# A change to a kernel

A Trainium2 kernel in Tile for eight cores. Each change is traced through the code before it is run; then its result is given, and at the end why.

## The inputs

From the reference program:

~~~python
kernel_name = 'mk_macaron_d1_jaxref_r8_36e828'
~~~

The reference program's inputs, by name, type and shape, before any split over the cores:

~~~text
L0_attn_x: bfloat16 [4, 1024, 128]
L0_attn_W_qkv: bfloat16 [128, 128]
L0_attn_W_o: bfloat16 [128, 128]
L0_ffn_ln_g: bfloat16 [128]
L0_ffn_ln_b: bfloat16 [128]
L0_ffn_router_w: bfloat16 [128, 8]
L0_ffn_eg: bfloat16 [8, 128]
L0_ffn_eb: bfloat16 [8, 128]
L0_ffn_W1: bfloat16 [8, 128, 512]
L0_ffn_b1: bfloat16 [8, 512]
L0_ffn_W2: bfloat16 [8, 128, 512]
L0_ffn_b2: bfloat16 [8, 512]
L0_ffn_Wo: bfloat16 [8, 512, 128]
L0_ffn_bo: bfloat16 [8, 128]
~~~

## The kernel

This version passes the check below.

~~~python
import concourse.bass as bass
import concourse.tile as tile
from concourse import mybir
from concourse.dve_ops import TENSOR_ADD_SAT, TENSOR_MUL_SAT
from concourse.libnrt import (
    PhysicalAddress,
    get_dma_mask_from_physical,
    logical_to_physical_core_id,
)
from concourse.kernels.custom_comms.operand import DstId, remote_transfer
A = mybir.ActivationFunctionType
OP = mybir.AluOpType
F32 = mybir.dt.float32
F32R = mybir.dt.float32r
BF = mybir.dt.bfloat16
F16 = mybir.dt.float16
EPS = 1e-5
NE = 8
G8 = [list(range(8))]
ISQ = 1.0 / 8.0**0.5
def input_shard_spec():
    return {
        "L0_attn_x": (("core_a", "core_b"), "hbm", None),
        "L0_attn_W_qkv": ("hbm", None),
    }
def send(tc, cc, sem, target, src, slot, neng, only=None):
    for arm in tc.SwitchCoreId([mybir.EngineType.Pool], n=512):
        rank = arm.logical % 8
        tgt = target(rank)
        if tgt is None:
            continue
        dst = logical_to_physical_core_id(arm.logical - rank + tgt, arm.node_id_4, trn_type="TRN2")
        pa = PhysicalAddress.from_phys(dst)
        mask = get_dma_mask_from_physical(arm.pa.phys, dst)
        engines = [e for e in range(16) if mask >> e & 1]
        engines = engines[(rank * neng) % len(engines):][:neng] if neng < len(engines) else engines
        cc.remote_dma_fused(
            [
                remote_transfer(
                    dst_ids=[DstId(rid=pa.rid, pnc=pa.pnc)],
                    dma_engine_mask=sum(1 << e for e in engines),
                    remote_sem=sem.sem,
                    src=src,
                    dst=slot(rank),
                )
            ]
        )
def kernel(tc, ins, outs):
    nc = tc.nc
    x_in, w_qkv, w_o = ins["L0_attn_x"], ins["L0_attn_W_qkv"], ins["L0_attn_W_o"]
    g_in, b_in, r_in = ins["L0_ffn_ln_g"], ins["L0_ffn_ln_b"], ins["L0_ffn_router_w"]
    eg_in, eb_in = ins["L0_ffn_eg"], ins["L0_ffn_eb"]
    w1_in, b1_in, w2_in, b2_in = ins["L0_ffn_W1"], ins["L0_ffn_b1"], ins["L0_ffn_W2"], ins["L0_ffn_b2"]
    wo_in, bo_in = ins["L0_ffn_Wo"], ins["L0_ffn_bo"]
    out = outs[0]
    with tc.sbuf_pool(name="const", bufs=1) as cp:
        def ct(shape, dt, name):
            return cp.tile(shape, dt, name=name)
        xb = ct([128, 4, 128], BF, "xb")
        nc.sync.dma_start(out=xb[:], in_=x_in[0].rearrange("(p c) d -> p c d", c=4))
        gb = ct([128, 2, 128], BF, "gb")
        nc.scalar.dma_start(out=gb[:, 0, :], in_=g_in[:].partition_broadcast(128))
        nc.scalar.dma_start(out=gb[:, 1, :], in_=b_in[:].partition_broadcast(128))
        stage = ct([88, 128], BF, "stage")
        nc.sync.dma_start(out=stage[64:72, :], in_=eg_in[:, :])
        nc.sync.dma_start(out=stage[72:80, :], in_=eb_in[:, :])
        nc.scalar.dma_start(out=stage[32:64, :], in_=b2_in.rearrange("e (c h) -> (e c) h", h=128))
        nc.sync.dma_start(out=stage[0:32, :], in_=b1_in.rearrange("e (c h) -> (e c) h", h=128))
        rt = ct([128, NE], BF, "rt")
        nc.scalar.dma_start(out=rt[:], in_=r_in[:, :])
        nc.sync.dma_start(out=stage[80:88, :], in_=bo_in[:, :])
        b1row = ct([128, NE * 4, 128], BF, "b1row")
        nc.vector.memset(b1row[:], 0.0)
        nc.scalar.dma_start(out=b1row[0:1], in_=b1_in.rearrange("(o e) (c h) -> o (e c) h", o=1, h=128))
        mhalf = ct([128, 4], F32, "mhalf")
        nc.vector.memset(mhalf[:], -0.5)
        warm = ct([128, 1], F32, "warm")
        nc.vector.memset(warm[:], 0.0)
        nc.scalar.activation(warm[:], warm[:], A.Silu)
        ident = ct([128, 128], F32, "ident")
        nc.vector.memset(ident[:], 0.0)
        nc.gpsimd.affine_select(out=ident[:], in_=ident[:], compare_op=OP.not_equal, fill=1.0, base=0, pattern=[[-1, 128]], channel_multiplier=1)
        identb = ct([128, 128], BF, "identb")
        nc.vector.tensor_copy(identb[:], ident[:])
        identh = ct([128, 128], F16, "identh")
        nc.vector.tensor_copy(identh[:], ident[:])
        identr = ct([128, 128], F32R, "identr")
        nc.vector.tensor_copy(identr[:], ident[:])
        ones = ct([128, 512], BF, "ones")
        nc.vector.memset(ones[:], 1.0)
        lim = ct([128, 2], F32, "lim")
        nc.vector.memset(lim[:, 0:1], 1e4)
        nc.vector.memset(lim[:, 1:2], -1e4)
        hmask = ct([128, 2], F32, "hmask")
        nc.vector.memset(hmask[:], 0.0)
        for k in range(4):
            nc.vector.memset(hmask[32 * k : 32 * k + 32, k % 2 : k % 2 + 1], 1.0)
        neg20 = ct([128, 1], F32, "neg20")
        nc.vector.memset(neg20[:], -20.0)
        gbf = ct([128, 2, 128], F32, "gbf")
        nc.vector.tensor_copy(gbf[:], gb[:])
        rtf = ct([128, NE], F32, "rtf")
        nc.vector.tensor_copy(rtf[:], rt[:])
        x0 = ct([128, 4, 128], F32, "x0")
        nc.vector.tensor_copy(x0[:], xb[:])
        b2c = ct([128, 32], F32, "b2c")
        b2r = ct([128, 32], F32, "b2r")
        ege = ct([128, 24], F32, "ege")
        gdram = {t: nc.dram_tensor("gates" + t, [NE, 4, 128], F32) for t in "12"}
        with tc.psum_pool(name="ps0", bufs=1) as pp:
            st = pp.tile([128, 88], BF, name="st")
            nc.tensor.transpose(st[:], stage[:], identb[0:88, 0:88])
            nc.vector.tensor_copy(ege[:], st[:, 64:88])
            nc.vector.tensor_copy(b2r[:], st[:, 32:64])
            nc.vector.tensor_scalar(b2c[:], st[:, 32:64], 20.0, None, op0=OP.add)
        def stats(wp, src, tag):
            mv = wp.tile([128, 4, 2], F32, name="mv" + tag)
            for c in range(4):
                bs = wp.tile([128, 6], F32, name=f"bs{c}")
                nc.vector.bn_stats(bs[:], src[:, c, :])
                nc.vector.bn_aggr(mv[:, c, :], bs[:])
            return mv
        def rstd(wp, mv, s1, s2, tag):
            v = wp.tile([128, 4], F32, name="v" + tag)
            nc.vector.tensor_scalar(v[:], mv[:, :, 1], s1, s2, op0=OP.mult, op1=OP.add)
            r = wp.tile([128, 4], F32, name="r" + tag)
            nc.gpsimd.tensor_tensor(r[:], v[:], mhalf[:], op=OP.pow)
            return r
        def normalize(dst, src, mv, r):
            for c in range(4):
                nc.vector.tensor_scalar(dst[:, c, :], src[:, c, :], mv[:, c, 0:1], r[:, c : c + 1], op0=OP.subtract, op1=OP.mult)
        def load_weights(lo, hi):
            for e in range(lo, hi):
                nc.gpsimd.dma_start(out=w2[:, e, :], in_=w2_in[e])
                nc.gpsimd.dma_start(out=w1[:, e, :], in_=w1_in[e])
                nc.gpsimd.dma_start(out=wo[:, e], in_=wo_in[e].rearrange("(c h) d -> h c d", h=128))
        def ffn(xsrc, acc, tag):
            with tc.sbuf_pool(name="f" + tag, bufs=1) as wp, tc.sbuf_pool(name="fw" + tag, bufs=3) as hp, tc.sbuf_pool(name="fy" + tag, bufs=4) as yp_:
                xeT = [wp.tile([128, 512], F32R, name=f"xe{e}") for e in range(NE)]
                G = wp.tile([128, NE, 512], F32, name="G")
                accT = wp.tile([128, 512], F32, name="accT")
                if tag == "1":
                    load_weights(0, 1)
                with tc.psum_pool(name="pr" + tag, bufs=1) as pp:
                    mv = stats(wp, xsrc, "a")
                    r = rstd(wp, mv, 1.0 + EPS, EPS * EPS, "a")
                    xf = wp.tile([128, 4, 128], F32, name="xf")
                    xc = wp.tile([128, 4, 128], F32, name="xc")
                    for c in range(4):
                        nc.vector.scalar_tensor_tensor(xc[:, c, :], xsrc[:, c, :], mv[:, c, 0:1], gbf[:, 0, :], op0=OP.subtract, op1=OP.mult)
                    for c in range(4):
                        nc.vector.scalar_tensor_tensor(xf[:, c, :], xc[:, c, :], r[:, c : c + 1], gbf[:, 1, :], op0=OP.mult, op1=OP.add)
                    mv2 = stats(wp, xf, "b")
                    r2 = rstd(wp, mv2, 1.0, EPS, "b")
                    if tag == "1":
                        load_weights(1, NE)
                    z = wp.tile([128, 4, 128], F32, name="z")
                    normalize(z, xf, mv2, r2)
                    zps = pp.tile([128, 512], F32, name="zps")
                    xps = pp.tile([128, 512], F32, name="xps")
                    for c in range(4):
                        nc.tensor.transpose(xps[:, c * 128 : c * 128 + 128], xf[:, c, :], ident[:])
                    for c in range(4):
                        nc.tensor.transpose(zps[:, c * 128 : c * 128 + 128], z[:, c, :], ident[:])
                    nc.vector.tensor_scalar(xeT[0][:], zps[:], ege[:, 0:1], ege[:, 8:9], op0=OP.mult, op1=OP.add)
                    xT = wp.tile([128, 4, 128], F32, name="xT")
                    nc.scalar.copy(xT[:], xps[:].rearrange("p (c t) -> p c t", c=4))
                    zT = wp.tile([128, 512], F32, name="zT")
                    nc.scalar.copy(zT[:], zps[:])
                    for e in range(1, NE):
                        nc.gpsimd.tensor_scalar(xeT[e][:], zT[:], ege[:, e : e + 1], ege[:, 8 + e : 9 + e], op0=OP.mult, op1=OP.add)
                    lps = pp.tile([128, 4, NE], F32, name="lps")
                    for c in range(4):
                        nc.tensor.matmul(lps[:, c, :], xT[:, c, :], rtf[:], start=True, stop=True)
                    lg = wp.tile([128, 4, NE], F32, name="lg")
                    nc.vector.tensor_copy(lg[:], lps[:])
                    top = wp.tile([128, 4, 8], F32, name="top")
                    for c in range(4):
                        nc.vector.max(top[:, c, :], lg[:, c, :])
                    d = wp.tile([128, 4], F32, name="d")
                    nc.vector.tensor_tensor(d[:], top[:, :, 0], top[:, :, 1], op=OP.subtract)
                    t = wp.tile([128, 4, 1], F32, name="t")
                    nc.scalar.activation(t[:, :, 0], d[:], A.Tanh, scale=0.5)
                    g2 = wp.tile([128, 4, 1], F32, name="g2")
                    nc.vector.tensor_scalar(g2[:], t[:], -0.25, 0.25, op0=OP.mult, op1=OP.add)
                    t2 = wp.tile([128, 4, 1], F32, name="t2")
                    nc.vector.tensor_scalar(t2[:], t[:], 0.5, None, op0=OP.mult)
                    a1 = wp.tile([128, 4, NE], F32, name="a1")
                    nc.vector.tensor_tensor(a1[:], lg[:], top[:, :, 1:2].to_broadcast([128, 4, NE]), op=OP.is_ge)
                    nc.vector.tensor_tensor(a1[:], a1[:], g2[:].to_broadcast([128, 4, NE]), op=OP.mult)
                    gate = wp.tile([128, NE, 4], F32, name="gate")
                    gv = gate[:].rearrange("p e c -> p c e")
                    nc.vector.tensor_tensor(gv, lg[:], top[:, :, 0:1].to_broadcast([128, 4, NE]), op=OP.is_ge)
                    nc.vector.tensor_tensor(gv, gv, t2[:].to_broadcast([128, 4, NE]), op=OP.mult)
                    nc.vector.tensor_tensor(gv, gv, a1[:], op=OP.add)
                    gT = pp.tile([32, 128], F32, name="gT")
                    nc.tensor.transpose(gT[:], gate[:].rearrange("p e c -> p (e c)"), ident[:])
                    gS = wp.tile([32, 128], F32, name="gS")
                    nc.vector.tensor_copy(gS[:], gT[:])
                    nc.sync.dma_start(out=gdram[tag].rearrange("e c p -> (e c) p"), in_=gS[:])
                    for e in range(NE):
                        nc.sync.dma_start(out=G[:, e], in_=gdram[tag][e].rearrange("c p -> (c p)").partition_broadcast(128))
                with tc.psum_pool(name="ph" + tag, bufs=3) as pp, tc.psum_pool(name="py" + tag, bufs=2) as py:
                    for e in range(NE):
                        hs = []
                        for j in range(2):
                            p2 = pp.tile([128, 2, 512], F32, name="ph")
                            p1 = pp.tile([128, 2, 512], F32, name="ph")
                            for k in range(2):
                                c = 2 * j + k
                                nc.tensor.matmul(p2[:, k, :], w2[:, e, c * 128 : c * 128 + 128], xeT[e][:], start=True, stop=True)
                            for k in range(2):
                                c = 2 * j + k
                                nc.tensor.matmul(p1[:, k, :], b1row[:, e * 4 + c, :], ones[:], start=True, stop=False)
                                nc.tensor.matmul(p1[:, k, :], w1[:, e, c * 128 : c * 128 + 128], xeT[e][:], start=False, stop=True)
                            u = hp.tile([128, 2, 512], F32, name="u")
                            s = hp.tile([128, 2, 512], F32, name="s")
                            h = hp.tile([128, 2, 512], F32R, name="h")
                            i = e * 4 + 2 * j
                            if False:
                                nc.vector.custom_op(TENSOR_ADD_SAT, out=u[:], in0=p2[:], in1=b2r[:, i : i + 2].unsqueeze(2).to_broadcast([128, 2, 512]), s0=20.0, s1=-20.0)
                                nc.scalar.activation(s[:], u[:], A.Silu)
                                nc.vector.custom_op(TENSOR_MUL_SAT, out=h[:], in0=s[:], in1=p1[:], s0=1e4, s1=-1e4)
                            else:
                                for k in range(2):
                                    nc.scalar.activation(u[:, k, :], p2[:, k, :], A.Relu, bias=b2c[:, i + k : i + k + 1])
                                nc.scalar.activation(s[:], u[:], A.Silu, bias=neg20[:])
                                v = hp.tile([128, 2, 512], F32, name="v")
                                nc.vector.scalar_tensor_tensor(v[:], s[:], 20.0, p1[:], op0=OP.min, op1=OP.mult)
                                nc.vector.tensor_scalar(h[:], v[:], 1e4, -1e4, op0=OP.min, op1=OP.max)
                            hs.append(h)
                        yp = py.tile([128, 512], F32, name="yp")
                        for c in range(4):
                            nc.tensor.matmul(yp[:], wo[:, e, c, :], hs[c // 2][:, c % 2, :], start=(c == 0), stop=(c == 3))
                        yc = yp_.tile([128, 512], F32, name="yc")
                        nc.vector.custom_op(TENSOR_ADD_SAT, out=yc[:], in0=yp[:], in1=ege[:, 16 + e : 17 + e].to_broadcast([128, 512]), s0=1e4, s1=-1e4)
                        eng = nc.vector if e == NE - 1 else nc.gpsimd
                        dst = accT if e == 0 else yc
                        eng.tensor_tensor(dst[:], yc[:], G[:, e], op=OP.mult)
                        if e:
                            eng.tensor_tensor(accT[:], accT[:], yc[:], op=OP.add)
                    xp = py.tile([128, 4, 128], F32, name="yp")
                    for c in range(4):
                        nc.tensor.transpose(xp[:, c, :], accT[:, c * 128 : c * 128 + 128], ident[:])
                    for c in range(4):
                        nc.vector.tensor_tensor(acc[:, c, :], xp[:, c, :], xsrc[:, c, :], op=OP.add)
        w1 = ct([128, NE, 512], F32R, "w1")
        w2 = ct([128, NE, 512], F32R, "w2")
        wo = ct([128, NE, 4, 128], F32R, "wo")
        every = ct([128, 8, 512], BF, "every")
        x1 = ct([128, 4, 128], F32, "x1")
        ffn(x0, x1, "1")
        wq = ct([64, 128], BF, "wq")
        nc.sync.dma_start(out=wq[:], in_=w_qkv[:, :])
        half = nc.sync.partition_id() % 2
        wot = ct([128, 2, 64], BF, "wot")
        nc.sync.dma_start(out=wot[:, 0, :], in_=w_o[:, bass.ds(half * 64, 64)])
        nc.sync.dma_start(out=wot[:, 1, :], in_=w_o[:, bass.ds(64 - half * 64, 64)])
        nc.gpsimd.memset(every[:], 0.0)
        x2 = ct([128, 4, 128], F32, "x2")
        wqT = ct([128, 64], BF, "wqT")
        wqp = ct([128, 2, 4, 32], BF, "wqp")
        wotT = ct([128, 128], BF, "wotT")
        nc.vector.memset(wqp[:], 0.0)
        with tc.psum_pool(name="psw", bufs=1) as pp:
            t1 = pp.tile([128, 64], BF, name="t1")
            nc.tensor.transpose(t1[:], wq[:], identb[0:64, 0:64])
            nc.vector.tensor_copy(wqT[:], t1[:])
            nc.vector.tensor_copy(wqp[:, :, :, 0:8].rearrange("p g k f -> p (g k) f"), wqT[:].rearrange("p (h f) -> p h f", f=8))
            t2 = pp.tile([128, 128], BF, name="t2")
            nc.tensor.transpose(t2[:], wot[:].rearrange("p a f -> p (a f)"), identb[:])
            nc.vector.tensor_copy(wotT[:], t2[:])
        with tc.sbuf_pool(name="att", bufs=1) as ap, tc.sbuf_pool(name="ep", bufs=1) as ep, tc.sbuf_pool(name="fin", bufs=2) as fp:
            mv = stats(ap, x1, "q")
            r = rstd(ap, mv, 1.0, EPS, "q")
            n1 = ap.tile([128, 4, 128], F16, name="n1")
            normalize(n1, x1, mv, r)
            nc.scalar.activation(warm[:], x1[:, 0, 0:1], A.Exp, scale=0.0)
            nT = ap.tile([128, 512], F16, name="nT")
            nTo = ap.tile([128, 512], F16, name="nTo")
            with tc.psum_pool(name="pn", bufs=1) as pp:
                nps = pp.tile([128, 512], F16, name="nps")
                for c in range(4):
                    nc.tensor.transpose(nps[:, c * 128 : c * 128 + 128], n1[:, c, :], identh[:])
                nc.vector.tensor_copy(nT[:], nps[:])
            with tc.collective(replica_groups=G8, shared_outs=[nTo[:]], sems=1, alternate_barrier_sems=True) as cc:
                send(tc, cc, cc.sems[0], lambda r: r ^ 1, nT[:], lambda r: nTo[:], 16)
                cc.wait_inc(cc.sems[0], 16, acquire=[nTo[:]])
            qT = [[ap.tile([128, 512], F16, name=f"qT{g}{hf}") for hf in range(2)] for g in range(2)]
            qz = [[ap.tile([128, 2, 512], F16, name=f"qz{g}{hf}") for hf in range(2)] for g in range(2)]
            va = [ap.tile([128, 4, 8, 32], F16, name=f"va{hf}") for hf in range(2)]
            at = ap.tile([128, 2, 4, 64], F16, name="at")
            ato = ap.tile([128, 4, 64], F16, name="ato")
            nc.gpsimd.memset(va[0][:], 1.0)
            nc.gpsimd.memset(va[1][:], 1.0)
            with tc.psum_pool(name="pS", bufs=2) as pS, tc.psum_pool(name="pT", bufs=1) as pT, tc.psum_pool(name="pO", bufs=1) as pO:
                def project_q(hf, nt, g):
                    qp = pT.tile([128, 2, 512], F32, name="T")
                    nc.tensor.matmul(qp[:, 0], wqp[:, g].rearrange("p k f -> p (k f)"), nt[:], start=True, stop=True)
                    nc.vector.tensor_copy(qT[g][hf][:], qp[:, 0])
                    nc.scalar.activation(qz[g][hf][:, 0, :], qp[:, 0], A.Copy, scale=hmask[:, 0:1])
                    nc.vector.tensor_scalar(qz[g][hf][:, 1, :], qT[g][hf][:], hmask[:, 1:2], None, op0=OP.mult)
                def project_v(hf, nt):
                    vpt = pT.tile([128, 2, 512], F32, name="T")
                    vp = vpt[:, 0, 0:256].rearrange("p (c f) -> p c f", c=4)
                    for c in range(4):
                        nc.tensor.matmul(vp[:, c, :], nt[:, c * 128 : c * 128 + 128], wqT[:], start=True, stop=True)
                    nc.vector.tensor_copy(va[hf][:, :, :, 0:8], vp[:].rearrange("p c (h f) -> p c h f", f=8))
                def unit(g, E, i, lo, hi, kp):
                    hj = lo // 512
                    S = pS.tile([128, 2, 512], F32, name="S")
                    for k in range(2):
                        nc.tensor.matmul(
                            S[:, k, 0 : hi - lo],
                            qz[g][i // 4][64 * k : 64 * k + 64, kp, 128 * (i % 4) : 128 * (i % 4) + 128],
                            qT[g][hj][64 * k : 64 * k + 64, lo - 512 * hj : hi - 512 * hj],
                            start=True,
                            stop=True,
                            tile_position=(64 * k, 0),
                        )
                    nc.scalar.activation(E[i // 2][hj][:, i % 2, kp::2, lo - 512 * hj : hi - 512 * hj], S[:, :, 0 : hi - lo], A.Exp, scale=ISQ)
                def flip(E, i, jp):
                    js = [jj for jj in (2 * jp, 2 * jp + 1) if jj > i]
                    if not js:
                        return
                    T = pT.tile([128, 2, 16, 64], BF, name="T")
                    nb = 4 * len(js)
                    for b in range(nb):
                        jj, k = js[b // 4], b % 4
                        for r in range(2):
                            nc.tensor.transpose(
                                T[:, r, b, :],
                                E[i // 2][jj // 4][64 * r : 64 * r + 64, i % 2, k, 128 * (jj % 4) : 128 * (jj % 4) + 128],
                                identb[64 * r : 64 * r + 64, 64 * r : 64 * r + 64],
                                tile_position=(64 * r, 0),
                            )
                    p0 = js[0] % 2
                    nc.vector.tensor_copy(
                        E[jp][i // 4][:, p0:2, :, 128 * (i % 4) : 128 * (i % 4) + 128].rearrange("p j k (r q) -> p (j k) r q", r=2),
                        T[:, :, 0:nb, :].rearrange("p r b q -> p b r q"),
                    )
                def av(g, E, O, i, nh, first, last):
                    for k in range(4):
                        nc.tensor.matmul(
                            O[32 * k : 32 * k + 32, :],
                            va[i // 4][:, i % 4, 4 * g + k, :],
                            E[i // 2][nh][:, i % 2, k, :],
                            start=first,
                            stop=last,
                            tile_position=(0, 32 * k),
                            skip_group_check=True,
                        )
                def finish1(g, O):
                    Os = fp.tile([128, 512], F32, name="Os")
                    nc.vector.tensor_copy(Os[:], O[:])
                    return Os
                def finish2(g, Os, nh):
                    D = pT.tile([128, 8, 4, 32], F32, name="T")
                    for c in range(4):
                        nc.tensor.transpose(D[:, c].rearrange("p k f -> p (k f)"), Os[:, 128 * c : 128 * c + 128], ident[:])
                    rc = fp.tile([128, 4, 4, 1], F32, name="rc")
                    nc.vector.reciprocal(rc[:], D[:, 0:4, :, 8:9])
                    nc.vector.tensor_tensor(
                        at[:, nh, :, 32 * g : 32 * g + 32].rearrange("p c (k f) -> p c k f", f=8),
                        D[:, 0:4, :, 0:8],
                        rc[:].to_broadcast([128, 4, 4, 8]),
                        op=OP.mult,
                    )
                HI = range(4, 8)
                TA = [(i, 128 * i, 512) for i in range(4)]
                TB = [(i, 512, 1024) for i in range(4)]
                TC = [(i, 128 * i, 1024) for i in range(4, 8)]
                Es, Os_ = {}, {}
                def tiles(g):
                    if g not in Es:
                        Es[g] = [[ep.tile([128, 2, 4, 512], BF, name=f"E{i}_{h}") for h in range(2)] for i in range(4)]
                        Os_[g] = [None, None]
                    return Es[g]
                def do_av(g, i, nh, first, last):
                    if first:
                        Os_[g][nh] = pO.tile([128, 512], F32, name=f"O{nh}")
                    av(g, Es[g], Os_[g][nh], i, nh, first, last)
                    if last:
                        Os_[g][nh] = finish1(g, Os_[g][nh])
                def do_f2(g, nh):
                    finish2(g, Os_[g][nh], nh)
                    if (g, nh) == (1, 1):
                        with tc.collective(replica_groups=G8, shared_outs=[ato[:]], sems=1, alternate_barrier_sems=True) as cc:
                            send(tc, cc, cc.sems[0], lambda r: r ^ 1, at[:, 1].rearrange("p c f -> p (c f)"), lambda r: ato[:].rearrange("p c f -> p (c f)"), 16)
                            cc.wait_inc(cc.sems[0], 16, acquire=[ato[:]])
                order = [(0, s, "A") for s in TA] + [(0, s, "B") for s in TB] + [(0, s, "C") for s in TC]
                order += [(1, s, "B") for s in TB] + [(1, s, "C") for s in TC] + [(1, s, "A") for s in TA]
                left = {(g, nh): 8 for g in range(2) for nh in range(2)}
                avq, f2q = [], []
                def push(n, g, i, nh):
                    k = left[g, nh]
                    left[g, nh] -= 1
                    avq.append((n, g, i, nh, k == 8, k == 1))
                def avstep(n, m):
                    while m and avq and avq[0][0] <= n:
                        _, g, i, nh, first, last = avq.pop(0)
                        do_av(g, i, nh, first, last)
                        if last:
                            f2q.append((n + 1, g, nh))
                        m -= 1
                def f2step(n):
                    while f2q and f2q[0][0] <= n:
                        do_f2(*f2q.pop(0)[1:])
                late = []
                def strip(n, g, i, lo, hi, kind):
                    E = tiles(g)
                    fl = [(E, i, jp) for jp in range(lo // 256, hi // 256) if 2 * jp + 1 > i]
                    unit(g, E, i, lo, hi, 0)
                    while late:
                        flip(*late.pop(0))
                    avstep(n, 2)
                    unit(g, E, i, lo, hi, 1)
                    return fl
                with tc.manual_schedule(engines={mybir.EngineType.PE}):
                    project_q(0, nT, 0)
                    flips = []
                    for n, (g, (i, lo, hi), kind) in enumerate(order):
                        if n == 1:
                            project_v(0, nT)
                        if n == 2:
                            project_q(0, nT, 1)
                        if n == 4:
                            project_q(1, nTo, 0)
                        if n == 5:
                            project_v(1, nTo)
                        if n == 7:
                            project_q(1, nTo, 1)
                        nxt = strip(n, g, i, lo, hi, kind)
                        if flips:
                            flip(*flips.pop(0))
                            late += flips
                        flips = nxt
                        f2step(n)
                        if len(avq) > 4:
                            avstep(n, 1)
                        push(n + 1, g, i, 0 if kind == "A" else 1)
                        if kind == "B" and i == 3:
                            for m in HI:
                                push(n + 3, g, m, 0)
                    n = len(order)
                    for f in late + flips:
                        flip(*f)
                    avstep(n + 9, 99)
                    f2step(n + 99)
            with tc.psum_pool(name="pz", bufs=1) as pp:
                af = ap.tile([128, 4, 128], F16, name="af")
                nc.vector.tensor_copy(af[:, :, 64:128], ato[:])
                nc.vector.tensor_copy(af[:, :, 0:64], at[:, 0])
                aps = pp.tile([128, 4, 128], F16, name="aps")
                for c in range(4):
                    nc.tensor.transpose(aps[:, c, :], af[:, c, :], identh[:])
                aT = ap.tile([128, 4, 128], F16, name="aT")
                nc.vector.tensor_copy(aT[:], aps[:])
                for c in range(4):
                    op = pp.tile([128, 128], F32, name=f"op{c}")
                    nc.tensor.matmul(op[:], aT[:, c, :], wotT[:], start=True, stop=True)
                    nc.vector.tensor_tensor(x2[:, c, :], op[:], x1[:, c, :], op=OP.add)
                nc.scalar.activation(warm[:], x2[:, 0, 0:1], A.Silu)
        res = ct([128, 4, 128], BF, "res")
        ffn(x2, res, "2")
        with tc.collective(replica_groups=G8, shared_outs=[every[:]], sems=1, alternate_barrier_sems=True) as cc:
            sem = cc.sems[0]
            for arm in tc.SwitchCoreId([mybir.EngineType.Pool], n=512):
                rank = arm.logical % 8
                dst = logical_to_physical_core_id(arm.logical - rank, arm.node_id_4, trn_type="TRN2")
                pa = PhysicalAddress.from_phys(dst)
                mask = get_dma_mask_from_physical(arm.pa.phys, dst)
                engines = [e for e in range(16) if mask >> e & 1][:8]
                cc.remote_dma_fused(
                    [
                        remote_transfer(
                            dst_ids=[DstId(rid=pa.rid, pnc=pa.pnc)],
                            dma_engine_mask=sum(1 << e for e in engines),
                            remote_sem=sem.sem,
                            src=res[:].rearrange("p c d -> p (c d)"),
                            dst=every[:, rank, :],
                        )
                    ]
                )
                if rank == 0:
                    cc.wait_inc(sem, 64, acquire=[every[:]])
        nc.sync.dma_start(out=out.rearrange("b (h p c) d -> p (b h) (c d)", h=2, p=128), in_=every[:])
~~~

## The check

Each version is built for the chip and then run in the instruction-level simulator with its race detector on. The run must end, and the outputs must be finite and agree with the reference within bounds. A version can fail by a data race, a semaphore race, a deadlock, NaN or inf, wrong values, a read of memory that it has not written, or a refusal by the build. The simulator fills memory that was never written with NaN and refuses most reads of bytes that still belong to an earlier tile. Tile gives a tile its slot at its first write; tiles of one tag take their slots in the order in which the code first writes them, while other ready work may be reordered; a deadlock over slots is found when the kernel is built. The race detector takes semaphore waits and drains, with what follows from them, as order. Queue order serves between TensorE's matmuls and transposes, except in the row-tile case below; on another engine it does not order a compute instruction's write after an earlier compute instruction's read, whatever the distance. It also counts as data races, when nothing orders them, two engines on one PSUM bank and 32-partition quadrant, reads included; two matmuls from different row tiles of one tiling mode into one bank and quadrant; and two Pool instructions in which different Q7 cores both read or both write the same 16 partitions, the cores being counted from each operand's start partition. A wait on an engine's compute instruction covers its earlier compute instructions. Most reads of SBUF or PSUM bytes last written under another tensor's name are refused, padding included.

## Change 1, to the kernel above

~~~diff
--- before.py
+++ after.py
@@ -295,14 +295,16 @@
             nc.gpsimd.memset(va[1][:], 1.0)
             with tc.psum_pool(name="pS", bufs=2) as pS, tc.psum_pool(name="pT", bufs=1) as pT, tc.psum_pool(name="pO", bufs=1) as pO:
                 def project_q(hf, nt, g):
-                    qp = pT.tile([128, 2, 512], F32, name="T")
-                    nc.tensor.matmul(qp[:, 0], wqp[:, g].rearrange("p k f -> p (k f)"), nt[:], start=True, stop=True)
-                    nc.vector.tensor_copy(qT[g][hf][:], qp[:, 0])
-                    nc.scalar.activation(qz[g][hf][:, 0, :], qp[:, 0], A.Copy, scale=hmask[:, 0:1])
+                    qp = pO.tile([128, 512], F32, name="O0")
+                    nc.tensor.matmul(qp[:], wqp[:, g].rearrange("p k f -> p (k f)"), nt[:], start=True, stop=True)
+                    nc.vector.tensor_copy(qT[g][hf][:], qp[:])
+                    if (hf, g) == (0, 0):
+                        nc.scalar.activation(qz[g][hf][:, 0, :], qp[:], A.Copy, scale=hmask[:, 0:1])
+                    else:
+                        nc.vector.tensor_scalar(qz[g][hf][:, 0, :], qT[g][hf][:], hmask[:, 0:1], None, op0=OP.mult)
                     nc.vector.tensor_scalar(qz[g][hf][:, 1, :], qT[g][hf][:], hmask[:, 1:2], None, op0=OP.mult)
                 def project_v(hf, nt):
-                    vpt = pT.tile([128, 2, 512], F32, name="T")
-                    vp = vpt[:, 0, 0:256].rearrange("p (c f) -> p c f", c=4)
+                    vp = pO.tile([128, 4, 64], F32, name="O1")
                     for c in range(4):
                         nc.tensor.matmul(vp[:, c, :], nt[:, c * 128 : c * 128 + 128], wqT[:], start=True, stop=True)
                     nc.vector.tensor_copy(va[hf][:, :, :, 0:8], vp[:].rearrange("p c (h f) -> p c h f", f=8))
@@ -319,26 +321,25 @@
                             tile_position=(64 * k, 0),
                         )
                     nc.scalar.activation(E[i // 2][hj][:, i % 2, kp::2, lo - 512 * hj : hi - 512 * hj], S[:, :, 0 : hi - lo], A.Exp, scale=ISQ)
-                def flip(E, i, jp):
-                    js = [jj for jj in (2 * jp, 2 * jp + 1) if jj > i]
-                    if not js:
-                        return
+                def flip(E, i, hj):
+                    js = [jj for jj in range(4 * hj, 4 * hj + 4) if jj > i]
                     T = pT.tile([128, 2, 16, 64], BF, name="T")
-                    nb = 4 * len(js)
-                    for b in range(nb):
+                    for b in range(4 * len(js)):
                         jj, k = js[b // 4], b % 4
                         for r in range(2):
                             nc.tensor.transpose(
                                 T[:, r, b, :],
-                                E[i // 2][jj // 4][64 * r : 64 * r + 64, i % 2, k, 128 * (jj % 4) : 128 * (jj % 4) + 128],
+                                E[i // 2][hj][64 * r : 64 * r + 64, i % 2, k, 128 * (jj % 4) : 128 * (jj % 4) + 128],
                                 identb[64 * r : 64 * r + 64, 64 * r : 64 * r + 64],
                                 tile_position=(64 * r, 0),
                             )
-                    p0 = js[0] % 2
-                    nc.vector.tensor_copy(
-                        E[jp][i // 4][:, p0:2, :, 128 * (i % 4) : 128 * (i % 4) + 128].rearrange("p j k (r q) -> p (j k) r q", r=2),
-                        T[:, :, 0:nb, :].rearrange("p r b q -> p b r q"),
-                    )
+                    for jp in sorted({jj // 2 for jj in js}):
+                        sub = [jj for jj in js if jj // 2 == jp]
+                        b0, nb, p0 = 4 * js.index(sub[0]), 4 * len(sub), sub[0] % 2
+                        nc.vector.tensor_copy(
+                            E[jp][i // 4][:, p0:2, :, 128 * (i % 4) : 128 * (i % 4) + 128].rearrange("p j k (r q) -> p (j k) r q", r=2),
+                            T[:, :, b0 : b0 + nb, :].rearrange("p r b q -> p b r q"),
+                        )
                 def av(g, E, O, i, nh, first, last):
                     for k in range(4):
                         nc.tensor.matmul(
@@ -369,7 +370,7 @@
                 HI = range(4, 8)
                 TA = [(i, 128 * i, 512) for i in range(4)]
                 TB = [(i, 512, 1024) for i in range(4)]
-                TC = [(i, 128 * i, 1024) for i in range(4, 8)]
+                TC = [(i, 128 * i, 1024) for i in HI]
                 Es, Os_ = {}, {}
                 def tiles(g):
                     if g not in Es:
@@ -406,44 +407,30 @@
                 def f2step(n):
                     while f2q and f2q[0][0] <= n:
                         do_f2(*f2q.pop(0)[1:])
-                late = []
-                def strip(n, g, i, lo, hi, kind):
-                    E = tiles(g)
-                    fl = [(E, i, jp) for jp in range(lo // 256, hi // 256) if 2 * jp + 1 > i]
-                    unit(g, E, i, lo, hi, 0)
-                    while late:
-                        flip(*late.pop(0))
-                    avstep(n, 2)
-                    unit(g, E, i, lo, hi, 1)
-                    return fl
+                proj = {0: (project_v, 0, nT), 1: (project_q, 1, nTo, 0), 2: (project_v, 1, nTo), 3: (project_q, 0, nT, 1), 4: (project_q, 1, nTo, 1)}
                 with tc.manual_schedule(engines={mybir.EngineType.PE}):
                     project_q(0, nT, 0)
                     flips = []
                     for n, (g, (i, lo, hi), kind) in enumerate(order):
-                        if n == 1:
-                            project_v(0, nT)
-                        if n == 2:
-                            project_q(0, nT, 1)
-                        if n == 4:
-                            project_q(1, nTo, 0)
-                        if n == 5:
-                            project_v(1, nTo)
-                        if n == 7:
-                            project_q(1, nTo, 1)
-                        nxt = strip(n, g, i, lo, hi, kind)
-                        if flips:
+                        E = tiles(g)
+                        unit(g, E, i, lo, hi, 0)
+                        avstep(n, 2)
+                        unit(g, E, i, lo, hi, 1)
+                        while flips:
                             flip(*flips.pop(0))
-                            late += flips
-                        flips = nxt
+                        if n in proj:
+                            proj[n][0](*proj[n][1:])
+                        if hi // 128 > i + 1:
+                            flips.append((E, i, lo // 512))
                         f2step(n)
                         if len(avq) > 4:
                             avstep(n, 1)
                         push(n + 1, g, i, 0 if kind == "A" else 1)
                         if kind == "B" and i == 3:
                             for m in HI:
-                                push(n + 3, g, m, 0)
+                                push(n + 2, g, m, 0)
                     n = len(order)
-                    for f in late + flips:
+                    for f in flips:
                         flip(*f)
                     avstep(n + 9, 99)
                     f2step(n + 99)
~~~

### Trace

1. Hunks in order.
 - `project_q`: tile moves from pool `pT`, name "T", to pool `pO`, name "O0", shape [128, 512] F32. The `qz[..][:, 0, :]` write moves to VectorE except for (0, 0).
 - `project_v`: tile moves to `pO`, name "O1", [128, 4, 64] F32.
 - `flip`: takes a half `hj`, transposes up to 16 blocks into one T, then does one copy per `jp`.
 - `TC`: `range(4, 8)` becomes `HI`.
 - Loop: `late` and `strip` go. A `proj` dictionary places projections at n = 0 to 4, after `avstep` and the flips. The HI pushes use n + 2.

2. PSUM space. `pS` is 2 slots × 4096 B = 4 banks, "T" is 2 banks, "O0" and "O1" are one bank each: 8 in all. Does `name` act as the tag? In `ffn`, `p2` and `p1` both carry name="ph" with bufs=3 at 2 banks, next to two one-bank "yp" slots: 6 + 2 = 8. Separate tags for `p1` and `p2` would need 14 banks. So the name is the tag, and the new projection tiles share the accumulators' single slots. Space fits: O0 needs 2048 B, and O1 is the larger of 1024 B and 2048 B.

3. New operands. `tensor_scalar` on VectorE reads `qT[g][hf]` (F16, SBUF), scales by `hmask[:, 0:1]` and writes F16 SBUF. It has one tensor input and a per-partition F32 scalar, which is legal. `qT` is written by the `tensor_copy` just above, and Tile tracks that read after write. For (0, 0), ScalarE and VectorE both read the O0 bank; Tile serializes two engines on one bank within a tensor, so that pair is ordered.

4. `flip`. For B, i = 0: `hj` = 1, js = 4..7, 16 blocks, b = 0..15, so T [128, 2, 16, 64] BF is filled exactly, 4096 B. jp = 2: b0 = 0, nb = 8, p0 = 0. jp = 3: b0 = 8, nb = 8. For A, i = 0: js = 1, 2, 3; jp = 0 gives sub = [1], nb = 4, p0 = 1; jp = 1 gives b0 = 4, nb = 8. For C, i = 6: js = [7], jp = 3, p0 = 1, nb = 4. Destination blocks number (2 − p0) × 4 = nb each time. r = 0 fills partitions 0-63 and r = 1 fills 64-127, as output of [64, 64] blocks?

5. That last point needs correcting: `T[:, r, b, :]` keeps all 128 partitions, because each input is [64, 128] and its transpose is [128, 64]. Row tile r = 0 writes bytes 0 to 2047 (16 × 64 × 2 B), one bank, and r = 1 the next. Different row tiles therefore stay in different banks. The condition `hi // 128 > i + 1` drops i = 3 of A (4 > 4) and i = 7 of C (8 > 8), the cases where js would be empty.

6. Are the projections in time for their readers? `qT[0][0]` is written before the loop and read at n = 0. `va[0]` is written at n = 0, first used by `av` at n = 1. `qT[0][1]` comes at n = 1 and is read by B at n = 4. `va[1]` comes at n = 2 and is used by HI at n ≥ 9. g = 1 starts at n = 12, after n = 3 and 4. The HI pushes carry n + 2 = 9, and the last B flip (from n = 7) is issued at n = 8. In code order every reader follows its writer.

7. Slot O1 by hand. n = 0: `project_v(0, nT)` takes it; n = 2: `project_v(1, nTo)` takes it after the first tile's copy. The first nh = 1 accumulator comes from `push(n + 1, g, i, 0 if kind == "A" else 1)` at n = 4, eligible at n = 5. No projection uses O1 after n = 2, so the tiles follow one another.

8. Slot O0 by hand.
 - Before the loop: `project_q(0, nT, 0)` takes O0; its readers are the copy and the ScalarE activation, which need nothing later.
 - n = 0: `avq` is empty, `avstep(0, 2)` does nothing. `proj[0]` uses O1. Then `push(1, 0, 0, 0)`: `left[0, 0]` is 8, so the entry is (1, 0, 0, 0, True, False).
 - n = 1: after the first unit, `avstep(1, 2)` finds `avq[0][0] <= 1`, pops that entry, and `do_av` runs `Os_[g][nh] = pO.tile([128, 512], F32, name=f"O{nh}")` with nh = 0. The four `av` matmuls write it: the accumulator now holds O0.
 - Still n = 1: second unit, the flip of n = 0, then `proj[1]` is `(project_q, 1, nTo, 0)`, which asks for another O0 tile with a matmul as its first write.

9. When does the accumulator of (0, 0) let go of O0? Eight `av` calls feed it: i = 0..3 from A, and the four HI entries. HI is pushed only at `kind == "B" and i == 3`, n = 7, eligible from n = 9. Only the eighth sets `last` and runs `finish1`, whose `tensor_copy(Os[:], O[:])` is the final read. So the tile is in use from n = 1 until at least n = 9.

10. Could the project_q matmul of n = 1 be placed behind those later `av` matmuls? `with tc.manual_schedule(engines={mybir.EngineType.PE}):` covers the loop, and TensorE work stands in code order. Tiles of one tag are also first written in code order, so the projection cannot go ahead of the accumulator either. Even with free reordering, the HI `av` calls read E tiles produced by C units (and B flips) from `qz[0][1]` and `qT[0][1]`, which this very projection writes: the data themselves close the cycle.

11. The cycle: the n = 1 projection needs slot O0; O0 is freed after the eighth `av` of (0, 0); that `av` needs the C strips' E; those need `qT[0][1]` from the n = 1 projection. bufs=1 gives no second slot. The old code kept projections on "T", which each flip releases through its own copies. `project_q` at n = 3 and n = 4 would meet the same held slot.

12. Remaining places. Removing `late` takes no explicit wait with it; T tiles are still taken and released one at a time. The `TC` hunk is the same range. Nothing in these steps comes earlier than the slot cycle, since it is found while the kernel is being built.

13. Weighing: the slot cycle on O0 is certain on every schedule, and no race, unwritten read or illegal operand was found beside it. The forecast is a deadlock over the single O0 slot, met at the n = 1 `project_q(1, nTo, 0)`.

Verdict before the run: it deadlocks (chance of passing: 3 in 100).

### Result

The version deadlocked.

~~~text
concourse.bass_interp.DeadlockException: Deadlock detected!
Tile O0_1364 (needed by I-1365, InstMatmult from kernel.py::299) is waiting for a slot of tag 'O0' (without tag= or offset=, a tile's tag is its name) of pool 'pO' (bufs=1); all of that tag's slots are held by O0_1328.
If the tiles on a line above must be live at the same time, raise bufs= for their tag or give some of them another tag.
Core 0, ins I-1366, InstTensorCopy from kernel.py::300 deadlocked waiting for instruction I-1365, InstMatmult from kernel.py::299 to complete in instruction I-1366
Core 0, ins I-1367, InstTensorScalarPtr from kernel.py::304 deadlocked waiting for instruction I-1366, InstTensorCopy from kernel.py::300 to complete in instruction I-1367
Core 0, ins I-1368, InstTensorScalarPtr from kernel.py::305 deadlocked waiting for instruction I-1366, InstTensorCopy from kernel.py::300 to complete in instruction I-1368
Core 0, ins I-1370, InstMatmult from kernel.py::315 deadlocked waiting for instruction I-1365, InstMatmult from kernel.py::299 to start in instruction I-1370
Core 0, ins I-1371, InstMatmult from kernel.py::315 deadlocked waiting for instruction I-1370, InstMatmult from kernel.py::315 to start in instruction I-1371
Core 0, ins I-1372, InstActivation from kernel.py::323 deadlocked waiting for instruction I-1371, InstMatmult from kernel.py::315 to complete in instruction I-1372
Core 0, ins I-1372, InstActivation from kernel.py::323 deadlocked waiting for instruction I-1370, InstMatmult from kernel.py::315 to complete in instruction I-1372
Core 0, ins I-1373, InstMatmult from kernel.py::345 deadlocked waiting for instruction I-1371, InstMatmult from kernel.py::315 to start in instruction I-1373
Core 0, ins I-1374, InstMatmult from kernel.py::345 deadlocked waiting for instruction I-1373, InstMatmult from kernel.py::345 to start in instruction I-1374
Core 0, ins I-1375, InstMatmult from kernel.py::345 deadlocked waiting for instruc
~~~

## Trying a fix

Steps 8 to 11 found this fault. O0_1328 is the accumulator of (0, 0), and O0_1364 is the tile of `project_q(1, nTo, 0)` whose matmul I-1365 waits. The `name="O0"` line can use a slot that stays free through n = 4: O1.

~~~diff
--- before.py
+++ after.py
@@ -296,5 +296,5 @@
             with tc.psum_pool(name="pS", bufs=2) as pS, tc.psum_pool(name="pT", bufs=1) as pT, tc.psum_pool(name="pO", bufs=1) as pO:
                 def project_q(hf, nt, g):
-                    qp = pO.tile([128, 512], F32, name="O0")
+                    qp = pO.tile([128, 512], F32, name="O1")
                     nc.tensor.matmul(qp[:], wqp[:, g].rearrange("p k f -> p (k f)"), nt[:], start=True, stop=True)
                     nc.vector.tensor_copy(qT[g][hf][:], qp[:])
~~~

All six projections now follow one another in O1, each released by its own copies or activation. The last is issued at n = 4; the first nh = 1 accumulator is popped at n = 5, so none meets a held slot. PSUM stays at eight banks. By hand count, accumulators and E tiles of g = 0 have their last reads before g = 1 rewrites those slots. The remaining risk is a fault outside the slots that the deadlock hid. Chance of passing: 91 in 100.

The patched version passed the check.

The run confirms that the projections fit in O1 before its first accumulator; the patched version was not run on a chip. It does not show that the merged flips or the shorter HI delay are safe alone. The patch cures the fault. It gives up the second slot for the projections, so `project_q` and `project_v` now follow one another in O1. Tag "T" of `pT` was another place for them.

## Why change 1 failed

In a pool with bufs=1, a tile whose first write stands in code order between the first and last use of another tile of its tag waits for a release that stands behind it. The check states the rule: tiles of one tag are first written in code order, and `manual_schedule` keeps TensorE's order too. Before the change the projections used "T" in `pT`, never an accumulator's slot.

On a chip. The build stops while the instructions are being ordered, so no program exists and nothing reaches a chip.

The trace in hindsight. Steps 8 and 9 decided it, and both hold.

Step 10 is false in "read E tiles produced by C units" and in having their inputs include `qz[0][1]`. For nh = 0 the HI `av` calls read `E[i // 2][0]`, filled by flips of the B strips. C has lo from 512 up, so its units write half 1. B units read `qz[0][0]` and `qT[0][1]`.

Step 11 repeats it in "needs the C strips' E". The cycle still closes through `qT[0][1]`, and through TensorE code order.

The first result settles that the name serves as tag, which step 2 inferred.

To carry over. When a short-lived tile is moved onto the tag of a long-lived PSUM accumulator in a bufs=1 pool, and the engine that writes both keeps code order, run the loop by hand and check that the first write of every short-lived tile stands before the accumulator's first write or after its last use.
